# A change to a kernel

A Trainium2 kernel in raw Bass. Each change is traced through the code before it is run; then its result is given, and at the end why.

## The inputs

From the reference program:

~~~python
kernel_name = 'mk_xattn_seq_d4_seqx_r2_4c1af9'
~~~

The reference program's inputs, by name, type and shape:

~~~text
x: float32 [8, 512, 512]
ctx_2048: float32 [8, 512, 1024]
mask_S_fk1: float32 [512]
mask_S_fk0: float32 [512]
L0_xattn_Wq: float32 [512, 1024]
L0_xattn_Wk: float32 [1024, 1024]
L0_xattn_Wv: float32 [1024, 1024]
L0_xattn_Wo: float32 [1024, 512]
L0_xattn_bo: float32 [512]
L0_xattn_token_indices_A: int32 [2]
L0_xattn_token_indices_B: int32 [2]
L1_xattn_wq: float32 [512, 512]
L1_xattn_wk: float32 [1024, 128]
L1_xattn_wv: float32 [1024, 128]
L1_xattn_wo: float32 [512, 512]
L1_xattn_norm_w: float32 [512]
L2_xattn_wq: float32 [512, 512]
L2_xattn_wk: float32 [1024, 128]
L2_xattn_wv: float32 [1024, 128]
L2_xattn_wo: float32 [512, 512]
L2_xattn_norm_w: float32 [512]
L3_xattn_wq: float32 [512, 512]
L3_xattn_wk: float32 [1024, 128]
L3_xattn_wv: float32 [1024, 128]
L3_xattn_wo: float32 [512, 512]
L3_xattn_norm_w: float32 [512]
~~~

## The kernel

This version passes the check below. Parts that the changes do not touch are left out, as marked.

~~~python
from contextlib import ExitStack
import concourse.bass as bass
from concourse import mybir
P = 128
W = 512
F32 = mybir.dt.float32
F32R = mybir.dt.float32r
I32 = mybir.dt.int32
ALU = mybir.AluOpType
ACT = mybir.ActivationFunctionType
AX = mybir.AxisListType
B = 8
C = 512
CT = 1024
S = 512
INNER0 = 1024
INNER = 512
KV = 128
LAYERS = 3
PROJ = INNER0 + LAYERS * KV
KT = S // P
QT = S // P
CK = C // P
EPS = 1e-5
SUPPRESS = 20.0
DMA = 16
SHIFT = 96
BIAS = 64
def as_f32(ap):
    return ap.bitcast(F32)
def project_context(nc, name, ctx_t, weights, scratch, is_k):
    KC = CT // P
    VP = 3
    WB = PROJ // P if is_k else KT * VP
    NCH = KC // 2
    CHUNK_AT = {2 * j + 1: j for j in range(NCH)}
    with ExitStack() as mem:
        def sb(n, shape, dt):
            return mem.enter_context(nc.sbuf_tensor(f"{name}_{n}", shape, dt))
        def sem(n):
            return mem.enter_context(nc.semaphore(f"{name}_{n}"))
# ... lines 42 to 47 left out
        ps = mem.enter_context(nc.psum_tensor(f"{name}_ps", [P, 2, W], F32))
# ... lines 49 to 54 left out
        stored = [sem(f"stored{i}") for i in range(2)]
        w_rows = weights.rearrange("(k p) n -> p k n", p=P)
        taken = out_lo if is_k else out_hi
        def chunk_view(j):
            return raw[:, j % 2, 0:2 * S].rearrange("p (k s) -> p k s", k=2)
        def width(n):
            return W if is_k or n % VP < 2 else LAYERS * KV
        def raw_count(b, j):
            return b * (DMA * NCH // 2) + DMA * (KC // 2 + j // 2 + 1)
        block = mem.enter_context(nc.Block())
        @block.gpsimd
        def _(pool):
            for credit in (taken, *stored):
                pool.sem_inc(credit, 1)
        @block.sync
        def _(sp):
            def load(b, place, j):
                sp.wait_ge(lo_done, place * NCH + KC + j - 1)
                src = ctx_t[b].rearrange("(k p) s -> p k s", p=P)
                sp.dma_start(chunk_view(j), src[:, 2 * j:2 * j + 2, :]).then_inc(raw_in[j % 2], DMA)
            for k in range(KC):
                if k >= 2:
                    sp.wait_ge(lo_done, k - 1)
                sp.dma_start(raw[:, k % 2, :], w_rows[:, k, :]).then_inc(raw_in[k % 2], DMA)
            for j in range(NCH):
                load(0, 0, j)
            with sp.Fori(0, B // 2) as bb:
                for par in range(2):
                    b = bb * 2 + par
                    for n in range(WB):
                        m = par * WB + n
                        sp.wait_ge(taken, 1 + b * WB + n + 1)
                        if is_k:
                            dst = scratch[b, n].rearrange("c p s -> p c s")
                        else:
                            dst = scratch[b, n // VP][:, (n % VP) * W:(n % VP) * W + width(n)]\
                                .rearrange("p (c s) -> p c s", c=1)
                        src = out[m % 2][:, :, 0:width(n)]
                        sp.dma_start(dst, as_f32(src) if is_k else src).then_inc(stored[m % 2], DMA)
                        if n in CHUNK_AT:
                            load((b + 1) % B, b + 1, CHUNK_AT[n])
            for i in range(2):
                sp.wait_ge(stored[i], 1 + DMA * WB * B // 2)
        @block.scalar
        def _(act):
            def round_chunk(place, par, j):
                act.wait_ge(raw_in[j % 2], raw_count(place, j))
                act.activation(c_hi[par][:, 2 * j:2 * j + 2, :], chunk_view(j), ACT.Copy).then_inc(hi_done, 1)
            for k in range(KC):
                act.wait_ge(raw_in[k % 2], DMA * (k // 2 + 1))
                act.activation(w_hi[:, k, :], raw[:, k % 2, :], ACT.Copy).then_inc(hi_done, 1)
            for j in range(NCH):
                round_chunk(0, 0, j)
            with act.Fori(0, B // 2) as bb:
                for par in range(2):
                    b = bb * 2 + par
                    for n in range(WB):
                        m = par * WB + n
                        w = width(n)
                        act.wait_ge(block_done, b * WB + n + 1)
                        act.wait_ge(stored[m % 2], 1 + bb * (DMA * WB) + DMA * (m // 2))
                        act.activation(out[m % 2][:, 0, 0:w], ps[:, m % 2, 0:w], ACT.Copy).then_inc(out_hi, 1)
                        if n in CHUNK_AT:
                            round_chunk(b + 1, 1 - par, CHUNK_AT[n])
        @block.vector
        def _(dve):
            def rest_chunk(place, par, j):
                dve.wait_ge(hi_done, place * NCH + KC + j + 1)
                dve.tensor_tensor(c_lo[par][:, 2 * j:2 * j + 2, :], chunk_view(j),
                                  as_f32(c_hi[par][:, 2 * j:2 * j + 2, :]), ALU.subtract).then_inc(lo_done, 1)
            for k in range(KC):
                dve.wait_ge(hi_done, k + 1)
                dve.tensor_tensor(w_lo[:, k, :], raw[:, k % 2, :], as_f32(w_hi[:, k, :]), ALU.subtract)\
                    .then_inc(lo_done, 1)
            for j in range(NCH):
                rest_chunk(0, 0, j)
            with dve.Fori(0, B // 2) as bb:
                for par in range(2):
                    b = bb * 2 + par
                    for n in range(WB):
                        m = par * WB + n
                        if is_k:
                            dve.wait_ge(out_hi, b * WB + n + 1)
                            dve.tensor_tensor(out[m % 2][:, 1, :], ps[:, m % 2, :], as_f32(out[m % 2][:, 0, :]),
                                              ALU.subtract).then_inc(out_lo, 1)
                        if n in CHUNK_AT:
                            rest_chunk(b + 1, 1 - par, CHUNK_AT[n])
        @block.tensor
        def _(pe):
            with pe.Fori(0, B // 2) as bb:
                for par in range(2):
                    b = bb * 2 + par
                    pe.wait_ge(lo_done, (b + 1) * NCH + KC)
                    for n in range(WB):
                        m = par * WB + n
                        if par == 0 and n < 2:
                            pe.wait_ge(taken, 1 + b * WB)
                        else:
                            pe.wait_ge(taken, 1 + b * WB + n - 1)
                        for k in range(KC):
                            if is_k:
                                pairs = [(w, c[par][:, k, :]) for w, c in ((w_hi, c_hi), (w_hi, c_lo), (w_lo, c_hi))]
                                pairs = [(w[:, k, n * P:(n + 1) * P], c) for w, c in pairs]
                            else:
                                t, c0 = n // VP, (n % VP) * W
                                pairs = [(c[par][:, k, t * P:(t + 1) * P], w[:, k, c0:c0 + width(n)])
                                         for c, w in ((c_hi, w_hi), (c_hi, w_lo), (c_lo, w_hi))]
                            for i, (stationary, moving) in enumerate(pairs):
                                last = pe.matmul(ps[:, m % 2, 0:width(n)], stationary, moving,
                                                 start=(k == 0 and i == 0), stop=(k == KC - 1 and i == 2))
                        last.then_inc(block_done, 1)
class Kind:
    def __init__(self, layers, inner, head, shared_kv):
        self.layers = layers
        self.d = head
        self.T = inner // P
        self.H = P // head
        self.shared = shared_kv
        self.PASS = 4 * head // P
        self.NS = self.H // 2 * KT
        self.M = self.H * QT
        self.KHEADS = 1 if shared_kv else self.H
        assert self.M == 2 * self.NS and self.T % RING == 0
RING = 4
AHEAD = 3
def attention_layers(nc, name, kind, x_in, x_out, k_scratch, v_scratch, wq, wo, norm_w=None, bias=None):
    L, d, T, H, NS, M, PASS = kind.layers, kind.d, kind.T, kind.H, kind.NS, kind.M, kind.PASS
    N = L * B
    has_norm = norm_w is not None
    scale = d ** -0.5
    UT = T // RING
    PV = 2 * KT
    SPLIT_AT = T - AHEAD
    RS = 4 if kind.shared else 1
    RES = 4 if kind.shared else 2
    UR = CK // RES
    XT = CK if has_norm else CK // 2
    XC = CK // XT
    SQ = 2 * CK - 1
    with ExitStack() as mem:
        def sb(n, shape, dt):
            return mem.enter_context(nc.sbuf_tensor(f"{name}_{n}", shape, dt))
        def sem(n):
            return mem.enter_context(nc.semaphore(f"{name}_{n}"))
# ... lines 199 to 202 left out
        x_hi = sb("x_hi", [P, CK, S], F32R)
        x_lo = sb("x_lo", [P, CK, S], F32R)
        x_raw = sb("x_raw", [P, XT, S], F32)
# ... lines 206 to 213 left out
        probs = sb("probs", [P, NS, 2, S], F32)
        stage = sb("stage", [P, 2, S], F32)
# ... lines 216 to 218 left out
        ones = sb("ones", [P, P if has_norm else d], F32)
        if has_norm:
            w_raw = sb("w_raw", [P, 1, 4 * W], F32)
            qf = sb("qf", [P, S], F32)
            inv = sb("inv", [P, S], F32)
            sq = sb("sq", [P, 2, S], F32)
            ms = sb("ms", [P, 2, S], F32)
            nw = sb("nw", [P, CK], F32)
        else:
# ... lines 228 to 237 left out
        ps = mem.enter_context(nc.psum_tensor(f"{name}_ps", [P, 8, W], F32))
        MAXB, OUTB, DENB = (4, 5), 6, 7
        TURNB, QB, SUMB = 4, 5, 5
        OB = (4, 5, 2, 3)
# ... lines 242 to 251 left out
        x_in_s = sem("x_in")
        x_hi_done = sem("x_hi_done")
        x_split = sem("x_split")
        sq_step = sem("sq_step")
# ... lines 256 to 258 left out
        q_proj = sem("q_proj")
# ... lines 260 to 269 left out
        scored = sem("scored")
        exped = sem("exped")
        pv = sem("pv")
        recip_done = sem("recip_done")
        normed = sem("normed")
        o_hi = sem("o_hi")
        o_lo = sem("o_lo")
# ... lines 277 to 279 left out
        stored = [sem(f"stored{i}") for i in range(RES)]
        def bank(i):
            return ps[:, i, :]
        def k_head(h):
            return 0 if kind.shared else h
        def rows(p):
            return SHIFT if p == PASS - 1 else P
        def place(it, t):
            return (it + 1, t - T) if t >= T else (it, t)
        def ring_count(it, t):
            return it * UT + t // RING + 1
        WCH = 2 * T * P * CK // (4 * W)
        HALF = WCH // 2
        def chunk(w, c):
            src = w.rearrange("(k p) n -> p k n", p=P)
            n = src.shape[1] // HALF
            return src[:, (c % HALF) * n:(c % HALF + 1) * n, :]
        def raw_chunk(c, slot):
            n = (CK if c < HALF else T) // HALF
            return w_raw[:, slot, :].rearrange("p (k n) -> p k n", k=n), range((c % HALF) * n, (c % HALF + 1) * n)
# ... lines 300 to 302 left out
        def _(sp):
            def load_k(it, t, n=None):
                s = t % RING
                b, l = (0, 0) if n is None else (n % B, n // B)
                for i, part in enumerate((0, 1, 0)):
                    at = (i * d) % P
                    dst = as_f32(k_ops[at:at + d, s, :, (i * d) // P, :])
                    if kind.shared:
                        src = k_scratch[b, INNER0 // P + l, part][t * d:(t + 1) * d, :]
                        src = src.rearrange("(h p) s -> p h s", h=1)
                    else:
                        src = k_scratch[b, t, part].rearrange("(h p) s -> p h s", h=H)
                    sp.dma_start(dst, src).then_inc(k_in[s], DMA)
            def load_q(it, t):
                s = t % RING
                sp.wait_ge(q_lo, it * T + t + 1)
                for h in range(H):
                    for i, part in enumerate((qn_hi, qn_hi, qn_lo)):
                        at = (i * d) % P
                        sp.dma_start(as_f32(q_ops[at:at + d, s, h, (i * d) // P, :]),
                                     as_f32(part[h * d:(h + 1) * d, :])).then_inc(q_in[s], DMA)
            def load_v(t, n=None):
                b, l = (0, 0) if n is None else (n % B, n // B)
                src = v_scratch[b].rearrange("k p n -> p k n")
                if kind.shared:
                    sp.dma_start(v[:, :, :], src[:, :, bass.ds(INNER0 + l * KV, KV)]).then_inc(v_in, DMA)
                else:
                    sp.dma_start(v[:, :, :], src[:, :, t * P:(t + 1) * P]).then_inc(v_in, DMA)
            def load_x(b, c):
                src = x_in[b].rearrange("(k p) s -> p k s", p=P)[:, c * XT:(c + 1) * XT, :]
                sp.dma_start(x_raw[:, :, :], src).then_inc(x_in_s, DMA)
# ... lines 334 to 368 left out
            with sp.Fori(0, N) as it:
                nxt = (it + 1) % N
                for t in range(T):
# ... lines 372 to 389 left out
                    if t == SPLIT_AT:
                        for c in range(1, XC):
                            sp.wait_ge(x_split, (it + 1) * XC + c)
                            load_x(nxt % B, c)
                    if t == T - 1:
                        src = x_in[it % B]
                        sp.wait_ge(added, 1 + it * CK)
                        if not has_norm:
                            sp.wait_ge(x_split, (it + 2) * XC)
                        for o in range(RS):
                            sp.dma_start(x_res[:, o, :], src[o * P:(o + 1) * P, :]).then_inc(res_in[o], DMA)
                    if not kind.shared:
                        sp.wait_ge(pv, 1 + (it * T + t + 1) * PV)
                        load_v((t + 1) % T, it if t + 1 < T else nxt)
                    if t < T - 1:
                        load_q(it_q, t_q)
                if kind.shared:
                    sp.wait_ge(pv, 1 + (it + 1) * (T * PV))
                    load_v(0, nxt)
                for o in range(CK):
                    sp.wait_ge(added, 1 + it * CK + o + 1)
                    sp.dma_start(x_out[it % B][o * P:(o + 1) * P, :], results[:, o % RES, :])                        .then_inc(stored[o % RES], DMA)
                    if o + RS < CK:
                        sp.dma_start(x_res[:, (o + RS) % RS, :],
# ... lines 414 to 416 left out
            for i in range(RES):
                sp.wait_ge(stored[i], 1 + N * UR * DMA)
            sp.wait_ge(x_in_s, (N + 1) * XC * DMA)
            for t in range(AHEAD):
                sp.wait_ge(k_in[t], ring_count(N, t) * (3 * DMA))
# ... lines 422 to 424 left out
        def _(pool):
            for credit in (scored, pv, added, normed, *stored):
                pool.sem_inc(credit, 1)
            pool.memset(ident[:, :], 0.0).then_inc(consts, 1)
            pool.wait_ge(consts, 1)
            pool.affine_select(out=ident[:, :], in_=ident[:, :], compare_op=ALU.not_equal, fill=1.0, base=0,
                               pattern=[[-1, P]], channel_multiplier=1).then_inc(consts, 1)
            if not has_norm:
                pool.iota(key_no_i, pattern=[[1, S]], base=0, channel_multiplier=0).then_inc(consts, 1)
            def split_x(n):
                for c in range(XC):
                    pool.wait_ge(x_hi_done, n * XC + c + 1)
                    for k in range(XT):
                        last = pool.tensor_tensor(x_lo[:, c * XT + k, :], x_raw[:, k, :],
                                                  as_f32(x_hi[:, c * XT + k, :]), ALU.subtract)
                    last.then_inc(x_split, 1)
            def squares(n):
                pool.wait_ge(x_in_s, (n + 1) * DMA)
                first = n * SQ
                pool.tensor_tensor(sq[:, 0, :], x_raw[:, 0, :], x_raw[:, 0, :], ALU.mult).then_inc(sq_step, 1)
                for k in range(1, CK):
                    pool.tensor_tensor(sq[:, 1, :], x_raw[:, k, :], x_raw[:, k, :], ALU.mult).then_inc(sq_step, 1)
                    pool.wait_ge(sq_step, first + 2 * k)
                    pool.tensor_tensor(sq[:, 0, :], sq[:, 0, :], sq[:, 1, :], ALU.add).then_inc(sq_step, 1)
                    if k < CK - 1:
                        pool.wait_ge(sq_step, first + 2 * k + 1)
            def rest_q(it, t):
                if has_norm:
                    pool.wait_ge(q_hi, it * T + t + 1)
                    pool.tensor_tensor(qn_lo[:, :], qf[:, :], as_f32(qn_hi[:, :]), ALU.subtract).then_inc(q_lo, 1)
            def rest_output(it, t):
                pool.wait_ge(o_hi, it * T + t + 1)
                pool.tensor_tensor(a_lo[:, t, :], stage[:, t % 2, :], as_f32(a_hi[:, t, :]), ALU.subtract)\
                    .then_inc(o_lo, 1)
            if has_norm:
                squares(0)
            split_x(0)
            for t in range(AHEAD):
                rest_q(0, t)
            with pool.Fori(0, N) as it:
                for t in range(T):
                    if t > 0:
                        rest_output(it, t - 1)
                    if t == SPLIT_AT:
                        split_x(it + 1)
                    if t == T - 1:
                        rest_output(it, t)
                    rest_q(*place(it, t + AHEAD))
                    if has_norm and t == SPLIT_AT - 1:
                        squares(it + 1)
        @block.scalar
        def _(act):
            def round_chunk(c, slot, count, l=0):
                act.wait_ge(w_in[slot], count * DMA)
                raw, ks = raw_chunk(c, slot)
                if c < HALF and has_norm:
                    act.wait_ge(nw_in, (l + 1) * DMA)
                for i, k in enumerate(ks):
                    if c < HALF and has_norm:
                        ins = act.activation(wq_hi[:, k, :], raw[:, i, :], ACT.Copy, scale=nw[:, k:k + 1])
                    else:
                        ins = act.activation((wq_hi if c < HALF else wo_hi)[:, k, :], raw[:, i, :], ACT.Copy)
                ins.then_inc(w_rounded, 1)
            def round_x(n, c):
                act.wait_ge(x_in_s, (n * XC + c + 1) * DMA)
                act.activation(x_hi[:, c * XT:(c + 1) * XT, :], x_raw[:, :, :], ACT.Copy).then_inc(x_hi_done, 1)
            def inv_rms(n):
                act.wait_ge(ms_step, 2 * (n + 1))
                act.activation(inv[:, :], ms[:, 1, :], ACT.Sqrt, scale=scale * scale).then_inc(inv_done, 1)
            def round_q(it, t, first=False):
                if has_norm:
                    act.wait_ge(q_taken, it * T + t + 1)
                else:
                    act.wait_ge(q_proj, it * T + t + 1)
                if not first:
                    it_p, t_p = (it, t - 1) if t > 0 else (it - 1, T - 1)
                    act.wait_ge(q_in[t_p % RING], ring_count(it_p, t_p) * (3 * H * DMA))
                if has_norm:
                    act.activation(qn_hi[:, :], qf[:, :], ACT.Copy).then_inc(q_hi, 1)
                else:
                    act.activation(qn_hi[:, :], bank(QB), ACT.Copy, scale=scale).then_inc(q_hi, 1)
            def shift(it, t):
                act.wait_ge(turned, it * T + t + 1)
                for h in range(H):
                    ins = act.activation(q_ops[SHIFT:SHIFT + 1, t % RING, h, PASS - 1, :],
                                         ps[32 * h:32 * h + 1, TURNB, :], ACT.Copy)
                ins.then_inc(shifted, 1)
            def round_output(it, t):
                act.wait_ge(normed, 1 + it * T + t + 1)
                act.activation(a_hi[:, t, :], stage[:, t % 2, :], ACT.Copy).then_inc(o_hi, 1)
            if has_norm:
                round_x(0, 0)
                round_chunk(0, 0, 1)
                inv_rms(0)
            else:
                for c in range(WCH):
                    round_chunk(c, c % 2, c // 2 + 1)
                    if c < XC:
                        round_x(0, c)
            for t in range(AHEAD):
                round_q(0, t, first=(t == 0))
            shift(0, 0)
            with act.Fori(0, N) as it:
                for t in range(T):
                    for s in range(NS):
                        act.wait_ge(scored, 1 + (it * T + t) * NS + s + 1)
                        act.activation(probs[:, s], ps[:, 2 * (s % 2):2 * (s % 2) + 2, :], ACT.Exp)\
                            .then_inc(exped, 1)
                        if t == SPLIT_AT and s % 2 == 1 and s // 2 < XC:
                            round_x(it + 1, s // 2)
                        if t > 0 and s == NS // 2:
                            round_output(it, t - 1)
                        if has_norm and t == 0 and s == NS // 2:
                            with act.If(it % B == 0):
# ... lines 539 to 542 left out
                    shift(*place(it, t + 1))
                    if has_norm and t == SPLIT_AT:
                        inv_rms(it + 1)
                    round_q(*place(it, t + AHEAD))
                    if t == T - 1:
                        round_output(it, t)
        @block.vector
        def _(dve):
            dve.memset(max_cols[:, :], 0.0).then_inc(consts_v, 1)
            dve.memset(ones[:, :], 1.0).then_inc(consts_v, 1)
            dve.memset(as_f32(q_ops[X0:P, :, :, PASS - 1, :]), 0.0).then_inc(consts_v, 1)
            dve.memset(as_f32(k_ops[X0:P, :, :, PASS - 1, :]), 0.0).then_inc(consts_v, 1)
            dve.wait_ge(consts_v, 4)
            dve.memset(as_f32(k_ops[SHIFT:SHIFT + 1, :, :, PASS - 1, :]), 1.0).then_inc(consts_v, 1)
            if not has_norm:
                dve.wait_ge(rows_in, 5 * DMA)
                dve.wait_ge(consts, 3)
                step = [0]
                def then(ins):
                    step[0] += 1
                    ins.then_inc(brow_step, 1)
                    dve.wait_ge(brow_step, step[0])
# ... lines 565 to 580 left out
            def rest_chunk(c, slot, count):
                dve.wait_ge(w_rounded, count)
                raw, ks = raw_chunk(c, slot)
                hi, lo = (wq_hi, wq_lo) if c < HALF else (wo_hi, wo_lo)
                for i, k in enumerate(ks):
                    if c < HALF and has_norm:
                        ins = dve.scalar_tensor_tensor(out=lo[:, k, :], in0=raw[:, i, :], scalar=nw[:, k:k + 1],
                                                       in1=as_f32(hi[:, k, :]), op0=ALU.mult, op1=ALU.subtract)
                    else:
                        ins = dve.tensor_tensor(lo[:, k, :], raw[:, i, :], as_f32(hi[:, k, :]), ALU.subtract)
                ins.then_inc(w_split, 1)
            def mean_square(n):
                dve.wait_ge(ssum_done, n + 1)
                dve.tensor_scalar(ms[:, 0, :], bank(SUMB), 1.0 / C, EPS, ALU.mult, ALU.add).then_inc(ms_step, 1)
                dve.wait_ge(ms_step, 2 * n + 1)
                dve.reciprocal(ms[:, 1, :], ms[:, 0, :]).then_inc(ms_step, 1)
            def take_q(it, t, first=False):
                if has_norm:
                    dve.wait_ge(q_proj, it * T + t + 1)
                    if not first:
                        dve.wait_ge(q_lo, it * T + t)
                    dve.wait_ge(inv_done, it + 1)
                    dve.tensor_tensor(qf[:, :], bank(QB), inv[:, :], ALU.mult).then_inc(q_taken, 1)
                else:
                    dve.wait_ge(q_hi, it * T + t + 1)
                    dve.scalar_tensor_tensor(out=qn_lo[:, :], in0=bank(QB), scalar=scale, in1=as_f32(qn_hi[:, :]),
                                             op0=ALU.mult, op1=ALU.subtract).then_inc(q_lo, 1)
            def reduce_max(it, t, n):
                dve.wait_ge(smax, (it * T + t) * M + n + 1)
                col = n % QT + 32 * (n // QT)
                dve.tensor_reduce(max_cols[:, col:col + 1], bank(MAXB[n % 2]),
                                  AX.X, ALU.max, negate=True).then_inc(reduced, 1)
            if has_norm:
                rest_chunk(0, 0, 1)
                mean_square(0)
            else:
                for c in range(WCH):
                    rest_chunk(c, c % 2, c + 1)
            for t in range(AHEAD):
                take_q(0, t, first=(t == 0))
            for n in range(M):
                reduce_max(0, 0, n)
            with dve.Fori(0, N) as it:
                for t in range(T):
                    for n in range(M):
                        reduce_max(*place(it, t + 1), n)
                        if has_norm and t == SPLIT_AT and n == NS:
                            mean_square(it + 1)
                        if has_norm and t == 0 and n == M // 2:
                            with dve.If(it % B == 0):
                                rest_chunk(1, 0, 2 * (it // B) + 2)
                        if has_norm and t == SPLIT_AT and n == M // 2 + 2:
                            with dve.If(it % B == B - 1):
                                rest_chunk(0, 0, 2 * (it // B) + 3)
                    dve.wait_ge(pv, 1 + (it * T + t + 1) * PV)
                    if t < 2:
                        if not has_norm:
                            dve.wait_ge(stored[t], 1 + it * (2 * DMA))
                    else:
                        dve.wait_ge(o_lo, it * T + t - 1)
                    dve.reciprocal(stage[:, t % 2, :], bank(DENB)).then_inc(recip_done, 1)
                    take_q(*place(it, t + AHEAD))
                    dve.wait_ge(recip_done, it * T + t + 1)
                    dve.tensor_tensor(stage[:, t % 2, :], bank(OUTB), stage[:, t % 2, :], ALU.mult).then_inc(normed, 1)
                for o in range(CK):
                    dve.wait_ge(o_proj, it * CK + o + 1)
                    dve.wait_ge(res_in[o % RS], (it * (CK // RS) + o // RS + 1) * DMA)
                    dve.wait_ge(stored[o % RES], 1 + it * (UR * DMA) + o // RES * DMA)
                    if has_norm:
                        ins = dve.tensor_tensor(results[:, o % RES, :], bank(OB[o]), x_res[:, o % RS, :], ALU.add)
# ... lines 651 to 656 left out
        def _(pe):
            bank_q = q_taken if has_norm else q_lo
            def sum_squares(n):
                pe.wait_ge(sq_step, (n + 1) * SQ)
                pe.matmul(bank(SUMB), ones[:, :], sq[:, 0, :], start=True, stop=True).then_inc(ssum_done, 1)
            def project_q(it, t, first=False):
                if t == 0:
                    pe.wait_ge(x_split, (it + 1) * XC)
                if t == 0 and has_norm:
                    pe.wait_ge(ms_step, 2 * it + 1)
                    if not first:
                        pe.wait_ge(w_split, 2 * (it // B) + 1)
                for k in range(CK):
                    for i, (w, x) in enumerate(((wq_hi, x_hi), (wq_hi, x_lo), (wq_lo, x_hi))):
                        last = pe.matmul(bank(QB), w[:, k, t * P:(t + 1) * P], x[:, k, :],
                                         start=(k == 0 and i == 0), stop=(k == CK - 1 and i == 2))
                last.then_inc(q_proj, 1)
            def maxima(it, t, n):
                s = t % RING
                if n == 0:
                    pe.wait_ge(k_in[s], ring_count(it, t) * (3 * DMA))
                    pe.wait_ge(q_in[s], ring_count(it, t) * (3 * H * DMA))
                elif n >= 2:
                    pe.wait_ge(reduced, (it * T + t) * M + n - 1)
                h, q = n // QT, n % QT
                for p in range(PASS):
                    last = pe.matmul(bank(MAXB[n % 2]), q_ops[0:rows(p), s, h, p, q * P:(q + 1) * P],
                                     k_ops[0:rows(p), s, k_head(h), p, :], start=(p == 0), stop=(p == PASS - 1))
                last.then_inc(smax, 1)
            def turn(it, t):
                pe.wait_ge(reduced, (it * T + t + 1) * M)
                for q in range(QT):
                    last = pe.transpose(ps[:, TURNB, q * P:(q + 1) * P], max_cols[:, q:q + P], ident[:, :])
                last.then_inc(turned, 1)
            def scores(it, t, n):
                s, kt, hp = t % RING, n // (H // 2), n % (H // 2)
                if n == 0:
                    pe.wait_ge(shifted, it * T + t + 1)
                if n >= 2:
                    pe.wait_ge(exped, (it * T + t) * NS + n - 1)
                for j in range(2):
                    h = 2 * hp + j
                    for p in range(PASS):
                        last = pe.matmul(bank(2 * (n % 2) + j), k_ops[:, s, k_head(h), p, kt * P:(kt + 1) * P],
                                         q_ops[:, s, h, p, :], start=(p == 0), stop=(p == PASS - 1))
                last.then_inc(scored, 1)
            def outputs(it, t, kt, part):
                if kt == 0 and part == 0:
                    if kind.shared:
                        if t == 0:
                            pe.wait_ge(v_in, (it + 1) * DMA)
                    else:
                        pe.wait_ge(v_in, (it * T + t + 1) * DMA)
                    pe.wait_ge(normed, 1 + it * T + t)
                pe.wait_ge(exped, (it * T + t) * NS + (kt + 1) * (H // 2))
                for h in range(H):
                    rhs = probs[:, kt * (H // 2) + h // 2, h % 2, :]
                    c0 = (t if kind.shared else h) * d
                    lhs = v[:, kt, c0:c0 + d] if part == 0 else ones[:, 0:d]
                    last = pe.matmul(ps[h * d:(h + 1) * d, OUTB if part == 0 else DENB, :], lhs, rhs,
                                     start=(kt == 0), stop=(kt == KT - 1), skip_group_check=True)
                last.then_inc(pv, 1)
            def project_out(o, tiles):
                for t in tiles:
                    for i, (w, a) in enumerate(((wo_hi, a_hi), (wo_hi, a_lo), (wo_lo, a_hi))):
                        last = pe.matmul(bank(OB[o]), w[:, t, o * P:(o + 1) * P], a[:, t, :],
                                         start=(t == 0 and i == 0), stop=(t == T - 1 and i == 2))
                if T - 1 in tiles:
                    last.then_inc(o_proj, 1)
            pe.wait_ge(consts, 2)
            pe.wait_ge(consts_v, 5)
# ... lines 728 to 737 left out
            for n in range(M):
                if n == 1:
                    pe.wait_ge(bank_q, AHEAD)
                maxima(0, 0, n)
            turn(0, 0)
            with pe.Fori(0, N) as it:
                for t in range(T):
                    pieces = [(kt, part) for kt in range(KT) for part in range(2)]
                    for n in range(H // 2):
                        if t == 0 and n == 1:
                            pe.wait_ge(added, 1 + it * CK)
                        scores(it, t, n)
                    if t == 0 and H == 2:
                        pe.wait_ge(added, 1 + it * CK)
                    for r in range(NS):
                        maxima(*place(it, t + 1), 2 * r)
                        if r == 0:
                            pe.wait_ge(bank_q, it * T + t + AHEAD)
                        summing = has_norm and t == SPLIT_AT and r == NS // 2
                        if summing:
# ... lines 758 to 760 left out
                            maxima(*place(it, t + 1), 2 * r + 1)
                        if H // 2 + r < NS:
                            scores(it, t, H // 2 + r)
                        upto = min((r + 1) * (PV // NS) if H == 2 else r, PV - 1)
                        while PV - len(pieces) < upto:
                            outputs(it, t, *pieces.pop(0))
                        if summing:
                            pe.wait_ge(ms_step, 2 * it + 3)
                            maxima(*place(it, t + 1), 2 * r + 1)
                    turn(*place(it, t + 1))
                    for piece in pieces:
                        outputs(it, t, *piece)
                    project_q(*place(it, t + AHEAD))
                if has_norm:
                    pe.wait_ge(w_split, 2 * (it // B) + 2)
                pe.wait_ge(o_lo, (it + 1) * T - 1)
                pe.wait_ge(shifted, (it + 1) * T + 1)
                project_out(0, range(T - 1))
                pe.wait_ge(bank_q, (it + 1) * T + AHEAD)
                project_out(1, range(T - 1))
                pe.wait_ge(o_lo, (it + 1) * T)
                project_out(0, [T - 1])
                project_out(1, [T - 1])
                pe.wait_ge(exped, (it + 1) * (T * NS))
                for o in range(2, CK):
                    project_out(o, range(T))
def build(nc, a, out):
    k_scratch = nc.dram_tensor("k_scratch", (B, PROJ // P, 2, P, S), F32, kind="Internal").ap()
    v_scratch = nc.dram_tensor("v_scratch", (B, KT, P, PROJ), F32, kind="Internal").ap()
    project_context(nc, "kp", a["ctx_t"], a["wk"], k_scratch, True)
    project_context(nc, "vp", a["ctx_t"], a["wv"], v_scratch, False)
    bias = dict(bo=a["bo"], mask_a=a["mask_a"], mask_b=a["mask_b"], tok_a=a["tok_a"], tok_b=a["tok_b"])
    attention_layers(nc, "a0", Kind(1, INNER0, 64, False), a["x_t"], out, k_scratch, v_scratch,
                     a["wq0"], a["wo0"], bias=bias)
    attention_layers(nc, "a1", Kind(LAYERS, INNER, 32, True), out, out, k_scratch, v_scratch,
                     a["wq"], a["wo"], norm_w=a["norm_w"])
def kernel(**inputs):
# ... lines 798 to 819 left out
    aps = {n: nc.dram_tensor(f"in_{n}", x.shape, mybir.dt.from_np(x.dtype), kind="ExternalInput").ap()
           for n, x in arrays.items()}
    out = nc.dram_tensor("out_t", (B, C, S), F32, kind="ExternalOutput").ap()
# ... lines 823 to 826 left out
~~~

## The check

Each version is built for the chip and then run in the instruction-level simulator with its race detector on. The run must end, and the outputs must be finite and agree with the reference within bounds. A version can fail by a data race, a semaphore race, a deadlock, NaN or inf, wrong values, a read of memory that it has not written, or a refusal by the build. The simulator fills memory that was never written with NaN and refuses most reads of bytes that still belong to an earlier tile.

## Change 1, to the kernel above

~~~diff
--- before.py
+++ after.py
@@ -183,14 +183,19 @@
     has_norm = norm_w is not None
     scale = d ** -0.5
     UT = T // RING
-    PV = 2 * KT
+    PRE = KT - 1 if has_norm else KT
+    SUMS = (PRE - 1) * (H // 2)
+    LATE = 1 if has_norm else 0
+    XAT = (5,) if has_norm else (3, 6)
+    OUT_AT = (2, 3, 5, NS - 1) if has_norm else (1, 2, 3)
+    PARTS, EARLY = 4, (3 if has_norm else 2)
     SPLIT_AT = T - AHEAD
     RS = 4 if kind.shared else 1
     RES = 4 if kind.shared else 2
     UR = CK // RES
     XT = CK if has_norm else CK // 2
     XC = CK // XT
-    SQ = 2 * CK - 1
+    SQ = CK
     with ExitStack() as mem:
         def sb(n, shape, dt):
             return mem.enter_context(nc.sbuf_tensor(f"{name}_{n}", shape, dt))
@@ -221,7 +226,7 @@
             w_raw = sb("w_raw", [P, 1, 4 * W], F32)
             qf = sb("qf", [P, S], F32)
             inv = sb("inv", [P, S], F32)
-            sq = sb("sq", [P, 2, S], F32)
+            sq = sb("sq", [P, CK, S], F32)
             ms = sb("ms", [P, 2, S], F32)
             nw = sb("nw", [P, CK], F32)
         else:
@@ -270,6 +275,8 @@
         scored = sem("scored")
         exped = sem("exped")
         pv = sem("pv")
+        summed = sem("summed")
+        den_done = sem("den_done")
         recip_done = sem("recip_done")
         normed = sem("normed")
         o_hi = sem("o_hi")
@@ -399,12 +406,12 @@
                         for o in range(RS):
                             sp.dma_start(x_res[:, o, :], src[o * P:(o + 1) * P, :]).then_inc(res_in[o], DMA)
                     if not kind.shared:
-                        sp.wait_ge(pv, 1 + (it * T + t + 1) * PV)
+                        sp.wait_ge(pv, 1 + (it * T + t + 1) * KT)
                         load_v((t + 1) % T, it if t + 1 < T else nxt)
                     if t < T - 1:
                         load_q(it_q, t_q)
                 if kind.shared:
-                    sp.wait_ge(pv, 1 + (it + 1) * (T * PV))
+                    sp.wait_ge(pv, 1 + (it + 1) * (T * KT))
                     load_v(0, nxt)
                 for o in range(CK):
                     sp.wait_ge(added, 1 + it * CK + o + 1)
@@ -431,23 +438,20 @@
                                pattern=[[-1, P]], channel_multiplier=1).then_inc(consts, 1)
             if not has_norm:
                 pool.iota(key_no_i, pattern=[[1, S]], base=0, channel_multiplier=0).then_inc(consts, 1)
-            def split_x(n):
-                for c in range(XC):
-                    pool.wait_ge(x_hi_done, n * XC + c + 1)
-                    for k in range(XT):
-                        last = pool.tensor_tensor(x_lo[:, c * XT + k, :], x_raw[:, k, :],
-                                                  as_f32(x_hi[:, c * XT + k, :]), ALU.subtract)
-                    last.then_inc(x_split, 1)
-            def squares(n):
-                pool.wait_ge(x_in_s, (n + 1) * DMA)
-                first = n * SQ
-                pool.tensor_tensor(sq[:, 0, :], x_raw[:, 0, :], x_raw[:, 0, :], ALU.mult).then_inc(sq_step, 1)
+            def sum_squares(n):
                 for k in range(1, CK):
-                    pool.tensor_tensor(sq[:, 1, :], x_raw[:, k, :], x_raw[:, k, :], ALU.mult).then_inc(sq_step, 1)
-                    pool.wait_ge(sq_step, first + 2 * k)
-                    pool.tensor_tensor(sq[:, 0, :], sq[:, 0, :], sq[:, 1, :], ALU.add).then_inc(sq_step, 1)
-                    if k < CK - 1:
-                        pool.wait_ge(sq_step, first + 2 * k + 1)
+                    pool.wait_ge(sq_step, n * SQ + k)
+                    pool.tensor_tensor(sq[:, 0, :], sq[:, 0, :], sq[:, k, :], ALU.add).then_inc(sq_step, 1)
+            def sum_probs(it, t):
+                for i in range(1, PRE):
+                    for hp in range(H // 2):
+                        n = i * (H // 2) + hp
+                        if n == H // 2:
+                            pool.wait_ge(pv, 1 + (it * T + t) * KT + 1)
+                        if i > 1:
+                            pool.wait_ge(summed, (it * T + t) * SUMS + n - H)
+                        pool.wait_ge(exped, (it * T + t) * NS + n + 1)
+                        pool.tensor_tensor(probs[:, hp], probs[:, hp], probs[:, n], ALU.add).then_inc(summed, 1)
             def rest_q(it, t):
                 if has_norm:
                     pool.wait_ge(q_hi, it * T + t + 1)
@@ -457,21 +461,19 @@
                 pool.tensor_tensor(a_lo[:, t, :], stage[:, t % 2, :], as_f32(a_hi[:, t, :]), ALU.subtract)\
                     .then_inc(o_lo, 1)
             if has_norm:
-                squares(0)
-            split_x(0)
+                sum_squares(0)
             for t in range(AHEAD):
                 rest_q(0, t)
             with pool.Fori(0, N) as it:
                 for t in range(T):
+                    sum_probs(it, t)
                     if t > 0:
                         rest_output(it, t - 1)
-                    if t == SPLIT_AT:
-                        split_x(it + 1)
+                    if has_norm and t == SPLIT_AT - 1:
+                        sum_squares(it + 1)
                     if t == T - 1:
                         rest_output(it, t)
                     rest_q(*place(it, t + AHEAD))
-                    if has_norm and t == SPLIT_AT - 1:
-                        squares(it + 1)
         @block.scalar
         def _(act):
             def round_chunk(c, slot, count, l=0):
@@ -488,6 +490,9 @@
             def round_x(n, c):
                 act.wait_ge(x_in_s, (n * XC + c + 1) * DMA)
                 act.activation(x_hi[:, c * XT:(c + 1) * XT, :], x_raw[:, :, :], ACT.Copy).then_inc(x_hi_done, 1)
+            def squares(n):
+                act.wait_ge(x_in_s, (n + 1) * DMA)
+                act.activation(sq[:, :, :], x_raw[:, :, :], ACT.Square).then_inc(sq_step, 1)
             def inv_rms(n):
                 act.wait_ge(ms_step, 2 * (n + 1))
                 act.activation(inv[:, :], ms[:, 1, :], ACT.Sqrt, scale=scale * scale).then_inc(inv_done, 1)
@@ -514,6 +519,7 @@
                 act.activation(a_hi[:, t, :], stage[:, t % 2, :], ACT.Copy).then_inc(o_hi, 1)
             if has_norm:
                 round_x(0, 0)
+                squares(0)
                 round_chunk(0, 0, 1)
                 inv_rms(0)
             else:
@@ -521,7 +527,7 @@
                     round_chunk(c, c % 2, c // 2 + 1)
                     if c < XC:
                         round_x(0, c)
-            for t in range(AHEAD):
+            for t in range(AHEAD - LATE):
                 round_q(0, t, first=(t == 0))
             shift(0, 0)
             with act.Fori(0, N) as it:
@@ -532,6 +538,8 @@
                             .then_inc(exped, 1)
                         if t == SPLIT_AT and s % 2 == 1 and s // 2 < XC:
                             round_x(it + 1, s // 2)
+                        if has_norm and s == 1:
+                            round_q(*place(it, t - 1 + AHEAD))
                         if t > 0 and s == NS // 2:
                             round_output(it, t - 1)
                         if has_norm and t == 0 and s == NS // 2:
@@ -543,9 +551,14 @@
                     shift(*place(it, t + 1))
                     if has_norm and t == SPLIT_AT:
                         inv_rms(it + 1)
-                    round_q(*place(it, t + AHEAD))
+                    if not has_norm:
+                        round_q(*place(it, t + AHEAD))
+                    if has_norm and t == SPLIT_AT - 1:
+                        squares(it + 1)
                     if t == T - 1:
                         round_output(it, t)
+            if has_norm:
+                round_q(N, AHEAD - 1)
         @block.vector
         def _(dve):
             dve.memset(max_cols[:, :], 0.0).then_inc(consts_v, 1)
@@ -610,12 +623,32 @@
                 col = n % QT + 32 * (n // QT)
                 dve.tensor_reduce(max_cols[:, col:col + 1], bank(MAXB[n % 2]),
                                   AX.X, ALU.max, negate=True).then_inc(reduced, 1)
+            def split_x(n, c):
+                dve.wait_ge(x_hi_done, n * XC + c + 1)
+                dve.tensor_tensor(x_lo[:, c * XT:(c + 1) * XT, :], x_raw[:, :, :],
+                                  as_f32(x_hi[:, c * XT:(c + 1) * XT, :]), ALU.subtract).then_inc(x_split, 1)
+            def reciprocals(it, t, parts):
+                n = S // PARTS
+                for i in parts:
+                    if i == 0:
+                        dve.wait_ge(den_done, it * T + t + 1)
+                        if not has_norm and t < 2:
+                            dve.wait_ge(stored[t], 1 + it * (2 * DMA))
+                        if t >= 2:
+                            dve.wait_ge(o_lo, it * T + t - 1)
+                    dve.reciprocal(stage[:, t % 2, i * n:(i + 1) * n], bank(DENB)[:, i * n:(i + 1) * n])                        .then_inc(recip_done, 1)
+            def normalise(it, t):
+                dve.wait_ge(recip_done, (it * T + t + 1) * PARTS)
+                dve.tensor_tensor(stage[:, t % 2, :], bank(OUTB), stage[:, t % 2, :], ALU.mult).then_inc(normed, 1)
             if has_norm:
+                split_x(0, 0)
                 rest_chunk(0, 0, 1)
                 mean_square(0)
             else:
                 for c in range(WCH):
                     rest_chunk(c, c % 2, c + 1)
+                    if c < XC:
+                        split_x(0, c)
             for t in range(AHEAD):
                 take_q(0, t, first=(t == 0))
             for n in range(M):
@@ -626,22 +659,28 @@
                         reduce_max(*place(it, t + 1), n)
                         if has_norm and t == SPLIT_AT and n == NS:
                             mean_square(it + 1)
+                        if t > 0 and n == 0:
+                            if not has_norm:
+                                reciprocals(it, t - 1, range(PARTS - 1, PARTS))
+                            else:
+                                normalise(it, t - 1)
+                        if t > 0 and n == 1 and not has_norm:
+                            normalise(it, t - 1)
+                        if t == SPLIT_AT and n in XAT:
+                            split_x(it + 1, XAT.index(n))
                         if has_norm and t == 0 and n == M // 2:
                             with dve.If(it % B == 0):
                                 rest_chunk(1, 0, 2 * (it // B) + 2)
                         if has_norm and t == SPLIT_AT and n == M // 2 + 2:
                             with dve.If(it % B == B - 1):
                                 rest_chunk(0, 0, 2 * (it // B) + 3)
-                    dve.wait_ge(pv, 1 + (it * T + t + 1) * PV)
-                    if t < 2:
-                        if not has_norm:
-                            dve.wait_ge(stored[t], 1 + it * (2 * DMA))
+                    reciprocals(it, t, range(EARLY))
+                    take_q(*place(it, t + AHEAD))
+                    if t < T - 1:
+                        reciprocals(it, t, range(EARLY, PARTS - 1 + LATE))
                     else:
-                        dve.wait_ge(o_lo, it * T + t - 1)
-                    dve.reciprocal(stage[:, t % 2, :], bank(DENB)).then_inc(recip_done, 1)
-                    take_q(*place(it, t + AHEAD))
-                    dve.wait_ge(recip_done, it * T + t + 1)
-                    dve.tensor_tensor(stage[:, t % 2, :], bank(OUTB), stage[:, t % 2, :], ALU.mult).then_inc(normed, 1)
+                        reciprocals(it, t, range(EARLY, PARTS))
+                        normalise(it, t)
                 for o in range(CK):
                     dve.wait_ge(o_proj, it * CK + o + 1)
                     dve.wait_ge(res_in[o % RS], (it * (CK // RS) + o // RS + 1) * DMA)
@@ -659,18 +698,19 @@
             def sum_squares(n):
                 pe.wait_ge(sq_step, (n + 1) * SQ)
                 pe.matmul(bank(SUMB), ones[:, :], sq[:, 0, :], start=True, stop=True).then_inc(ssum_done, 1)
-            def project_q(it, t, first=False):
-                if t == 0:
+            def project_q(it, t, tiles=range(CK), first=False):
+                if t == 0 and 0 in tiles:
                     pe.wait_ge(x_split, (it + 1) * XC)
-                if t == 0 and has_norm:
+                if t == 0 and 0 in tiles and has_norm:
                     pe.wait_ge(ms_step, 2 * it + 1)
                     if not first:
                         pe.wait_ge(w_split, 2 * (it // B) + 1)
-                for k in range(CK):
+                for k in tiles:
                     for i, (w, x) in enumerate(((wq_hi, x_hi), (wq_hi, x_lo), (wq_lo, x_hi))):
                         last = pe.matmul(bank(QB), w[:, k, t * P:(t + 1) * P], x[:, k, :],
                                          start=(k == 0 and i == 0), stop=(k == CK - 1 and i == 2))
-                last.then_inc(q_proj, 1)
+                if CK - 1 in tiles:
+                    last.then_inc(q_proj, 1)
             def maxima(it, t, n):
                 s = t % RING
                 if n == 0:
@@ -700,8 +740,8 @@
                         last = pe.matmul(bank(2 * (n % 2) + j), k_ops[:, s, k_head(h), p, kt * P:(kt + 1) * P],
                                          q_ops[:, s, h, p, :], start=(p == 0), stop=(p == PASS - 1))
                 last.then_inc(scored, 1)
-            def outputs(it, t, kt, part):
-                if kt == 0 and part == 0:
+            def outputs(it, t, kt):
+                if kt == 0:
                     if kind.shared:
                         if t == 0:
                             pe.wait_ge(v_in, (it + 1) * DMA)
@@ -710,12 +750,20 @@
                     pe.wait_ge(normed, 1 + it * T + t)
                 pe.wait_ge(exped, (it * T + t) * NS + (kt + 1) * (H // 2))
                 for h in range(H):
-                    rhs = probs[:, kt * (H // 2) + h // 2, h % 2, :]
                     c0 = (t if kind.shared else h) * d
-                    lhs = v[:, kt, c0:c0 + d] if part == 0 else ones[:, 0:d]
-                    last = pe.matmul(ps[h * d:(h + 1) * d, OUTB if part == 0 else DENB, :], lhs, rhs,
+                    last = pe.matmul(ps[h * d:(h + 1) * d, OUTB, :], v[:, kt, c0:c0 + d],
+                                     probs[:, kt * (H // 2) + h // 2, h % 2, :],
                                      start=(kt == 0), stop=(kt == KT - 1), skip_group_check=True)
                 last.then_inc(pv, 1)
+            def denominators(it, t):
+                pe.wait_ge(summed, (it * T + t + 1) * SUMS)
+                for kt in (0, *range(PRE, KT)):
+                    for h in range(H):
+                        last = pe.matmul(ps[h * d:(h + 1) * d, DENB, :], ones[:, 0:d],
+                                         probs[:, kt * (H // 2) + h // 2, h % 2, :],
+                                         start=(kt == 0), stop=(kt == 0 if PRE == KT else kt == KT - 1),
+                                         skip_group_check=True)
+                last.then_inc(den_done, 1)
             def project_out(o, tiles):
                 for t in tiles:
                     for i, (w, a) in enumerate(((wo_hi, a_hi), (wo_hi, a_lo), (wo_lo, a_hi))):
@@ -742,7 +790,6 @@
             turn(0, 0)
             with pe.Fori(0, N) as it:
                 for t in range(T):
-                    pieces = [(kt, part) for kt in range(KT) for part in range(2)]
                     for n in range(H // 2):
                         if t == 0 and n == 1:
                             pe.wait_ge(added, 1 + it * CK)
@@ -750,6 +797,8 @@
                     if t == 0 and H == 2:
                         pe.wait_ge(added, 1 + it * CK)
                     for r in range(NS):
+                        if has_norm and r == NS - 1:
+                            outputs(it, t, KT - 1)
                         maxima(*place(it, t + 1), 2 * r)
                         if r == 0:
                             pe.wait_ge(bank_q, it * T + t + AHEAD)
@@ -761,16 +810,22 @@
                             maxima(*place(it, t + 1), 2 * r + 1)
                         if H // 2 + r < NS:
                             scores(it, t, H // 2 + r)
-                        upto = min((r + 1) * (PV // NS) if H == 2 else r, PV - 1)
-                        while PV - len(pieces) < upto:
-                            outputs(it, t, *pieces.pop(0))
+                        if r in OUT_AT and not (r == NS - 1 and has_norm):
+                            outputs(it, t, OUT_AT.index(r))
                         if summing:
                             pe.wait_ge(ms_step, 2 * it + 3)
                             maxima(*place(it, t + 1), 2 * r + 1)
+                    if not has_norm:
+                        outputs(it, t, KT - 1)
+                    else:
+                        denominators(it, t)
                     turn(*place(it, t + 1))
-                    for piece in pieces:
-                        outputs(it, t, *piece)
-                    project_q(*place(it, t + AHEAD))
+                    if has_norm:
+                        project_q(*place(it, t + AHEAD))
+                    else:
+                        project_q(*place(it, t + AHEAD), tiles=range(CK // 2))
+                        denominators(it, t)
+                        project_q(*place(it, t + AHEAD), tiles=range(CK // 2, CK))
                 if has_norm:
                     pe.wait_ge(w_split, 2 * (it // B) + 2)
                 pe.wait_ge(o_lo, (it + 1) * T - 1)
~~~

### Trace

1. Hunks in order.
   - Constants: `PRE`, `SUMS`, `LATE`, `XAT`, `OUT_AT`, `PARTS`, `EARLY` are added and `SQ` becomes CK.
   - `sq` grows to [P, CK, S].
   - Semaphores `summed` and `den_done` are added.
   - The SP waits on `pv` count KT per tile instead of `PV`.
   - Pool loses `split_x` and the squaring. It gains `sum_squares` on `sq` and `sum_probs` on `probs`.
   - ACT gains `squares`, and `round_q` moves to `s == 1` in a1.
   - DVE gains `split_x`, `reciprocals` in four column parts, and `normalise`.
   - PE: `project_q` takes `tiles`, `outputs` loses its part, `denominators` writes DENB from summed `probs`, and the placement changes.

2. Numbers.
   - a0: d=64, H=2, T=8, NS=4, M=8, PRE=4, SUMS=(4-1)*1=3, SPLIT_AT=5, XC=2.
   - a1: d=32, H=4, T=4, NS=8, M=16, PRE=3, SUMS=(3-1)*2=4, SPLIT_AT=1, XC=1.
   - `sq` grows by 4 KiB per partition. The total cannot be formed, since allocations are left out.

3. `sum_squares(n)`, with SQ=4. ACT's single Square increments `sq_step` to 4n+1. The add for k=1 waits 4n+1, k=2 waits 4n+2 and k=3 waits 4n+3. Each add therefore waits for the one before, and the final count 4(n+1) is what PE waits for. This chain through `sq[:, 0, :]` is fully ordered.

4. `sum_probs` has the same shape of chain, through `probs[:, hp]`: each add reads and writes the running sum. Does `pool.wait_ge(summed, (it * T + t) * SUMS + n - H)` wait for the add before it?
   - a0, it=0, t=0. At n=1 the add makes `summed` 1 when complete. At n=2, which reads the `probs[:, 0]` written at n=1, the wait is for 0*3+2-2 = 0. At n=3 the wait is for 1, but the last writer, n=2, brings the count to 2.
   - a0, t=3: base 9. n=2 waits 9, already reached by tile 2; the n=1 add gives 10. n=3 waits 10, while 11 is needed.
   - Last trip, it=7, t=7: base 189. n=2 waits 189 and needs 190.
   - a1, t=0: n=2 and n=3 are the first adds (counts 1 and 2). n=4 reads `probs[:, 0]` written at n=2 and needs 1; it waits 0. n=5 needs 2 and waits 1.
   
   The wait is one short in both kinds.

5. Could `summed` start at one? The credit loop is `for credit in (scored, pv, added, normed, *stored)`, unchanged, so `summed` starts at 0. The consumer agrees: `denominators` waits `(it * T + t + 1) * SUMS` with no 1 added. The zero base is confirmed.

6. Could another wait order the two adds? Between n=1 and n=2 Pool also waits `exped` at n+1=3. ACT's exp of s=2 waits only `scored`; PE's scores of n=2 wait `exped` of s=0, and nothing on that path waits `summed` of the current tile. `pv` is waited only at n == H//2, before the first add. So no semaphore path leads from the n=1 add to the n=2 add.

7. Does Pool's own queue order them? The Trainium skill's GPSIMD page says completion of a Pool instruction does not hold back the next one; it gates only what waits on its semaphore. The hazard it measures is reads across cores, and here each core rereads its own partitions. For that case the page gives no completion guarantee between the instructions. The programming model asks for same-engine waits often, and the code follows that in its other such chains, among them `sq_step` in step 3, `consts` before `affine_select`, and `recip_done` before `normalise`. A read and a write of `probs[:, 0]` with only issue order between them is what the race detector looks for.

8. DENB and `stage`.
   - `reciprocals(it, t, ...)` waits `den_done`, then at t>=2 `o_lo >= it*T+t-1`, which covers `rest_output(t-2)`, the last reader of that slot.
   - Part 3 in a0 runs after reduce n=0 of the next tile. `normalise` waits `recip_done >= 4*(tile+1)`, and four parts are issued per tile in both kinds: a0 2+1+1 (last tile 2+2), a1 3+1.
   - PE's next `outputs` waits `normed` before overwriting OUTB, and precedes the next `denominators`, so DENB is free by then.

9. Deadlock in a0 around `normed`. `outputs(it, t, 0)` stands at r=1, after maxima 2 and 3. Maxima 3 needs `reduced` of n=1. DVE passes n=0, part 3, n=1 and `normalise(t-1)` without needing r=1's outputs. Pool's first add needs `pv` of kt=0, and the denominators come after all four outputs. The cycle does not close.

10. `split_x` on DVE.
    - a0 at t=5: n=3 needs `round_x` chunk 0 at s=1, whose scores are issued at r=0. n=6 needs chunk 1 at s=3, whose scores are issued at r=2, while maxima 6 is at r=3. Both are available in time.
    - The old `x_hi` readers, `project_q(it, 7)` at t=4, precede scores(5, 1) on PE, which ACT's exp waits for.

11. a1 `round_q` at s=1 of tile t handles tile t+2, and Pool's matching `rest_q` sits at the end of iteration t-1. Pool then waits for ACT's s=1 of tile t, which needs PE scores 0 and 1 of t. PE reaches those after `denominators(t-1)`, whose sums Pool has already issued. The final `round_q(N, AHEAD - 1)` balances `rest_q(N, 2)`.

12. `squares` reads `x_raw` after `round_x` in the prologue only; `split_x(0, 0)` waits `x_hi_done` alone. Whether the next load of `x_raw` could overtake it depends on SP lines that are left out (334 to 368 and 372 to 389), so it carries no weight here.

13. `probs` reuse: exp of tile t+1 waits `scored`, issued on PE after `denominators(t)`, which waits for all of `summed` for t. Matmuls complete in program order, so these overwrites are safe.

14. Weighing. The `summed` wait in `sum_probs` is one short on every tile of both kinds, and no other edge stands in for it. The first occurrence is a0, it=0, t=0, n=2, on `probs[:, 0]`. Counts elsewhere balance and no hang was found. The forecast is a data race on `probs` between consecutive Pool adds; the remaining doubt is whether the detector treats same-core Pool adds as ordered by the queue.

Verdict before the run: it fails with a data race (chance of passing: 10 in 100).

### Result

The version failed with a data race.

~~~text
RaceCondition: Single-core race (core 0)
READ(a0_probs) without proper synchronization with prior op WRITE(a0_probs) which is Pool instruction #9, but this READ is only synchronized with Pool instructions through #8.
Prior Instruction I-3124 :  PL TensorTensor wait:S[a0_exped]>=R[Pool_tmp_3120] out=[dt.float32@a0_probs_set:[[4096, 128], [1, 1024]]] in=[dt.float32@a0_probs_set:[[4096, 128], [1, 1024]], dt.float32@a0_probs_set+1024:[[4096, 128], [1, 1024]]] op=AluOpType.add  update:S[a0_summed]++1
Current Instruction I-3131 :  PL TensorTensor wait:S[a0_exped]>=R[Pool_tmp_3128] out=[dt.float32@a0_probs_set:[[4096, 128], [1, 1024]]] in=[dt.float32@a0_probs_set:[[4096, 128], [1, 1024]], dt.float32@a0_probs_set+2048:[[4096, 128], [1, 1024]]] op=AluOpType.add  update:S[a0_summed]++1
~~~

## Trying a fix

Step 4 found this fault. `I-3124`, Pool instruction #9, is the n=1 add writing `probs[:, 0]`; `I-3131` is the n=2 add reading it, synchronized only through #8. The writer n - H//2 brings `summed` to base + n - H + 1, which the repaired wait must name.

~~~diff
--- before.py
+++ after.py
@@ -450,5 +450,5 @@
                             pool.wait_ge(pv, 1 + (it * T + t) * KT + 1)
                         if i > 1:
-                            pool.wait_ge(summed, (it * T + t) * SUMS + n - H)
+                            pool.wait_ge(summed, (it * T + t) * SUMS + n - H + 1)
                         pool.wait_ge(exped, (it * T + t) * NS + n + 1)
                         pool.tensor_tensor(probs[:, hp], probs[:, hp], probs[:, n], ALU.add).then_inc(summed, 1)
~~~

In a0, n=2 and n=3 now wait for 1 and 2 above the base; in a1, n=4 and n=5 do the same, each count being reached by the last writer of that slot. Those adds stand earlier in the Pool queue, so the wait cannot deadlock. No count or space changes. The first race may have hidden another, chiefly the prologue read of `x_raw` by `squares`, whose reload rests on left-out SP lines. That risk is moderate. Chance of passing: 84 in 100.

The patched version passed the check.

The run confirms that the one count was the fault and that no second one shows in the check; the patched version was not run on a chip. The patch cures it: each later add now waits for exactly the add that wrote its sum. It keeps the whole change and gives up only the overlap of those dependent adds. The `x_raw` worry in the forecast rested on left-out SP lines, and the check reported nothing there.

## Why change 1 failed

The rule is the race detector's, printed in its message: a read needs synchronization with the prior Pool write, and issue order alone does not give it. Before the change nothing rewrote the exp results in `probs` in place: PE summed them into DENB by matmuls over all of KT.

The measured stale read on the Trainium skill's GPSIMD page is across cores, while each core here rereads its own partitions; harm on a chip is unclear and not run.

The trace in hindsight. Step 4 decided it, and steps 5 to 7 closed the other sources of order; they hold. The result settles the doubt in step 14: the detector does not take issue order on Pool as ordering two adds on the same partitions. Recounted, base 9 for t=3 in a0 and base 189 for the last trip (63*3) hold, as do the four `recip_done` parts per tile.

Step 12 left the load of `x_raw` against `squares` open on left-out lines. The patched version passed with those lines unchanged, so the check found no race there, though the printed lines alone do not show which wait orders it.

To carry over. When a change makes an instruction read what an earlier one on the same engine wrote, such as in a running sum, and a semaphore is to order them, work out for the first dependent pair the count that the semaphore holds once the writer completes, from its true start value. If the reader's wait names less than that count, look for another wait that orders the two.
